# A change to a kernel

A Trainium2 kernel in Tile for eight cores. Each change is traced through the code before it is run; then its result is given, and at the end why.

## The inputs

From the reference program:

~~~python
kernel_name = 'mk_flamingo_gated_d2_seqx_r4_e2530a'
~~~

The reference program's inputs, by name, type and shape, before any split over the cores:

~~~text
x: bfloat16 [8, 112, 256]
ctx_1024: bfloat16 [8, 375, 256]
g_xattn: bfloat16 [2]
g_ffn: bfloat16 [2]
L0_xattn_Wq: bfloat16 [256, 256]
L0_xattn_Wkv: bfloat16 [256, 512]
L0_xattn_Wp: bfloat16 [256, 256]
L0_xattn_bp: bfloat16 [256]
L0_xattn_ln_g: bfloat16 [16]
L0_xattn_ln_b: bfloat16 [16]
L0_ffn_weight: bfloat16 [256, 256]
L0_ffn_aux_weight1: bfloat16 [256, 256]
L0_ffn_aux_weight2: bfloat16 [256, 256]
L0_ffn_bias: bfloat16 [256]
L1_xattn_Wq1: bfloat16 [256, 512]
L1_xattn_Wk1: bfloat16 [256, 512]
L1_xattn_Wv1: bfloat16 [256, 512]
L1_xattn_Wk2: bfloat16 [256, 512]
L1_xattn_Wv2: bfloat16 [256, 512]
L1_xattn_Wo: bfloat16 [512, 256]
L1_xattn_bo: bfloat16 [256]
L1_ffn_gate_w: bfloat16 [8, 256]
L1_ffn_gate_up_proj: bfloat16 [8, 2048, 256]
L1_ffn_down_proj: bfloat16 [8, 256, 1024]
~~~

## The kernel

This version passes the check below.

~~~python
import concourse.bass as bass
from concourse import mybir
BF = mybir.dt.bfloat16
F16 = mybir.dt.float16
F32 = mybir.dt.float32
A = mybir.ActivationFunctionType
OP = mybir.AluOpType
X = mybir.AxisListType.X
GROUP = [list(range(8))]
EPS = 1e-5
ALL = ("core_a", "core_b", "hbm")
T, C = 112, 375
PARTS = ((0, 160), (160, 96))
CAP = 384
CHUNKS = ((0, 1), (0, 1), (0, 2), (0, 2), (1, 3), (1, 3), (2, 3), (2, 3))
LIMITS = (128, 256, 384, 256, 128)
def input_shard_spec():
    return {
        "x": (ALL, None, None),
        "ctx_1024": (ALL, None, None),
        "L1_ffn_gate_up_proj": (ALL, None, None),
        "L1_ffn_down_proj": (ALL, None, None),
    }
def kernel(tc, ins, outs):
    nc = tc.nc
    out = outs[0]
    with (
        tc.sbuf_pool(name="w", bufs=1) as wp,
        tc.sbuf_pool(name="sb", bufs=1) as sp,
        tc.sbuf_pool(name="rot", bufs=3) as rp,
        tc.psum_pool(name="ps", bufs=1) as pp,
    ):
        n_ps = [0]
        wide = tc.psum_pool(name="wide", bufs=1)
        s_pool = [(wide.__enter__(), 2)]
        def psum(tag, shape, dt=F32):
            n_ps[0] += 1
            pool = s_pool[0][0] if tag == "s" else pp
            bufs = {"s": s_pool[0][1], "st": 3}.get(tag, 1)
            return pool.tile(shape, dt, tag=tag, name=f"{tag}{n_ps[0]}", bufs=bufs)
        def sb(name, shape, dt=BF):
            return sp.tile(shape, dt, name=name, tag=name)
        def load(t, src):
            nc.sync.dma_start(out=t, in_=src)
        def rows(key):
            return ins[key].rearrange("(k p) n -> p k n", p=128)
        def wload(key, n):
            t = wp.tile([128, ins[key].shape[0] // 128, n], BF, name=key + "_t", tag=key)
            load(t[:], rows(key))
            return t
        def row(ap):
            return ap.rearrange("(o n) -> o n", o=1)
        ctx_t = sb("ctx_t", [125, 3, 256])
        load(ctx_t[:], ins["ctx_1024"][0].rearrange("(c p) f -> p c f", p=125))
        wk0 = wp.tile([128, 2, 256], BF, name="wk0", tag="wk0")
        load(wk0[:], rows("L0_xattn_Wkv")[:, :, 0:256])
        wq = wload("L0_xattn_Wq", 256)
        x_t = sb("x_t", [T, 256])
        load(x_t[:], ins["x"][0])
        fa1 = wload("L0_ffn_aux_weight1", 256)
        fw = wload("L0_ffn_weight", 256)
        fa2 = wload("L0_ffn_aux_weight2", 256)
        grow = sb("grow", [1, 2, 16])
        load(grow[:, 0, :], row(ins["L0_xattn_ln_g"]))
        load(grow[:, 1, :], row(ins["L0_xattn_ln_b"]))
        wv0 = wp.tile([128, 2, 256], BF, name="wv0", tag="wv0")
        load(wv0[:], rows("L0_xattn_Wkv")[:, :, 256:512])
        gates = sb("gates", [1, 4])
        load(gates[:, 0:2], row(ins["g_xattn"]))
        load(gates[:, 2:4], row(ins["g_ffn"]))
        bias = sb("bias", [1, 3, 256])
        load(bias[:, 0, :], row(ins["L0_xattn_bp"]))
        load(bias[:, 1, :], row(ins["L1_xattn_bo"]))
        load(bias[:, 2, :], row(ins["L0_ffn_bias"]))
        wpj = wload("L0_xattn_Wp", 256)
        wk2 = wload("L1_xattn_Wk2", 512)
        wv2 = wload("L1_xattn_Wv2", 512)
        wq1 = wload("L1_xattn_Wq1", 512)
        wk1 = wload("L1_xattn_Wk1", 512)
        wv1 = wload("L1_xattn_Wv1", 512)
        gun = wp.tile([128, 16, 256], BF, name="gun", tag="gun")
        for z in range(2):
            load(
                gun[:, 8 * z : 8 * z + 8, :],
                ins["L1_ffn_gate_up_proj"][0, 1024 * z : 1024 * (z + 1), :].rearrange("(i p) h -> p i h", p=128),
            )
        wo = wload("L1_xattn_Wo", 256)
        dnn = wp.tile([128, 2, 1024], BF, name="dnn", tag="dnn")
        load(dnn[:], ins["L1_ffn_down_proj"][0].rearrange("(k p) i -> p k i", p=128))
        gw = sb("gw", [8, 256])
        load(gw[:], ins["L1_ffn_gate_w"][:, :])
        order = tc.manual_schedule(
            engines={mybir.EngineType.PE, mybir.EngineType.Activation, mybir.EngineType.DVE}
        )
        order.__enter__()
        pool_order = tc.manual_schedule(engines={mybir.EngineType.Pool})
        pool_order.__enter__()
        ident = sb("ident", [128, 128])
        nc.gpsimd.memset(ident[:], 0.0)
        nc.gpsimd.affine_select(
            out=ident[:], in_=ident[:], compare_op=OP.not_equal, fill=1.0, base=0,
            pattern=[[-1, 128]], channel_multiplier=1,
        )
        nc.scalar.preload_act_table_set("natural_log_exp_and_others")
        identh = sb("identh", [128, 128], F16)
        epsc = sb("epsc", [128, 1], F32)
        nc.vector.memset(epsc[:], EPS)
        mhalf = sb("mhalf", [128, 1], F32)
        nc.vector.memset(mhalf[:], -0.5)
        ones = sb("ones", [128, 128])
        nc.vector.memset(ones[:], 1.0)
        p_dve = nc.vector.partition_id()
        own = bass.ds(p_dve, 1)
        q_nat = sb("q_nat", [T, 16, 32], F16)
        nc.vector.memset(q_nat[:], 0.0)
        k_nat = sb("k_nat", [125, 3, 16, 32], F16)
        nc.vector.memset(k_nat[:], 0.0)
        nc.vector.memset(k_nat[:, :, :, 16:17], 0.25)
        nc.gpsimd.tensor_copy(identh[:], ident[:])
        gro = sb("gro", [1, 2, 4, 32])
        nc.gpsimd.memset(gro[:], 0.0)
        nc.gpsimd.memset(gro[:, 0, :, 16:17], 1.0)
        cen = sb("cen", [128, 2, 256])
        nc.gpsimd.memset(cen[:], -1.0 / 256)
        for k in range(2):
            nc.gpsimd.affine_select(
                out=cen[:, k, :], in_=cen[:, k, :], compare_op=OP.not_equal, fill=1.0 - 1.0 / 256, base=128 * k,
                pattern=[[-1, 256]], channel_multiplier=1,
            )
        def warm_pe(n, tag="o"):
            p = psum(tag, [128, 4, 128])
            for _ in range(n):
                nc.tensor.matmul(p[:], ident[:], ident[:].unsqueeze(1).broadcast_to([128, 4, 128]), start=True, stop=True)
        def ln_stats(src, name, on_act=False):
            st = rp.tile([T, 6], F32, tag="ln_st", name=name + "_st")
            nc.vector.bn_stats(st[:], src)
            mv = rp.tile([T, 2], F32, tag="ln_mv", name=name + "_mv")
            nc.vector.bn_aggr(mv[:], st[:])
            rs = rp.tile([T, 1], F32, tag="ln_rs", name=name + "_rs")
            ve = rp.tile([T, 1], F32, tag="ln_ve", name=name + "_ve")
            if on_act:
                nc.scalar.activation(ve[:], mv[:, 1:2], A.Ln, bias=epsc[0:T, :])
                nc.scalar.activation(rs[:], ve[:], A.Exp, scale=-0.5)
            else:
                nc.vector.tensor_scalar_add(ve[:], mv[:, 1:2], EPS)
                nc.gpsimd.tensor_tensor(rs[:], ve[:], mhalf[0:T, :], op=OP.pow)
            return mv, rs
        def transpose2(dst, src, dt, idt, tag="st"):
            p = psum(tag, [128, 2, T], dt)
            for k in range(2):
                nc.tensor.transpose(p[:, k, :], src[:, k * 128 : (k + 1) * 128], idt[0:T, 0:T])
            nc.vector.tensor_copy(dst, p[:])
        def centre(key, src, mu, eng0, eng1):
            mb = sb("mb" + key, [128, 2, 16], F16)
            eng0.tensor_scalar(mb[:], mu[:], 1.0 / 16, None, op0=OP.mult)
            wc = sb("wc" + key, [128, 2, 16, 16], F16)
            for k, eng in enumerate((eng0, eng1)):
                eng.tensor_tensor(
                    wc[:, k], src[:, k, :].rearrange("p (h d) -> p h d", d=16),
                    mb[:, k, :].unsqueeze(2).broadcast_to([128, 16, 16]), op=OP.subtract,
                )
            return wc
        def sumsq(src_ps, np_, nch, name):
            sq = sb(name + "_sq", [np_, nch, 256], F32)
            nc.scalar.activation(sq[:], src_ps, A.Square)
            ss = sb(name + "_ss", [np_, nch * 16], F32)
            nc.vector.reduce_sum(ss[:], sq[:].rearrange("p c (h d) -> p (c h) d", d=16), axis=X)
            return ss
        def rstd(ss, np_, nch, name):
            ve = sb(name + "_ve", [np_, nch * 16], F32)
            nc.scalar.activation(ve[:], ss[:], A.Ln, bias=epsc[0:np_, :], scale=1.0 / 16)
            rs = sb(name + "_rs", [np_, nch * 16], F32)
            nc.scalar.activation(rs[:], ve[:], A.Exp, scale=-0.5)
            return rs
        def head_scale(dst, src_ps, rs, np_, nch):
            for c in range(nch):
                nc.vector.tensor_tensor(
                    dst[:, c], src_ps[:, c, :].rearrange("p (h d) -> p h d", d=16),
                    rs[:, c * 16 : (c + 1) * 16].unsqueeze(2).broadcast_to([np_, 16, 16]), op=OP.mult,
                )
        wcT = sb("wcT", [128, 2, 256])
        wa1T = sb("wa1T", [128, 2, 256])
        w012 = sb("w012", [128, 2, 256])
        def fold(step, eng, tag="s"):
            lhs, rhs, dst = ((fw, cen, wcT), (fa1, wcT, wa1T), (wa1T, fa2, w012))[step]
            p = psum(tag, [128, 2, 256])
            for m in range(2):
                for k in range(2):
                    nc.tensor.matmul(
                        p[:, m, :], lhs[:, k, m * 128 : (m + 1) * 128], rhs[:, k, :], start=(k == 0), stop=(k == 1)
                    )
            eng(dst[:], p[:])
        warm_pe(2)
        ctxT = sb("ctxT", [128, 2, C])
        for k in range(2):
            pt = psum("st", [128, 3, 128], BF)
            for c in range(3):
                nc.tensor.transpose(pt[:, c, 0:125], ctx_t[:, c, k * 128 : (k + 1) * 128], ident[0:125, 0:125])
            nc.scalar.copy(ctxT[:, k, :].rearrange("p (c f) -> p c f", c=3), pt[:, :, 0:125])
        warm_pe(2)
        muk = sb("muk", [128, 2, 16], F32)
        nc.vector.reduce_sum(muk[:], wk0[:].rearrange("p k (h d) -> p k h d", d=16), axis=X)
        wkc = centre("k", wk0, muk, nc.vector, nc.gpsimd)
        for z in range(2):
            nc.gpsimd.tensor_copy(gro[:, z, :, 0:16], grow[:, z, :].unsqueeze(1).broadcast_to([1, 4, 16]))
        mvx, rsx = ln_stats(x_t[:], "lnx", True)
        v0 = sb("v0", [125, 3, 16, 17], F16)
        nc.gpsimd.memset(v0[:, :, :, 16:17], 1.0)
        kpa = psum("s", [125, 2, 256])
        kpq = psum("s", [125, 2, 512])
        kpb, qp = kpq[:, 0:1, 0:256], kpq[0:T, 1:2, 0:256]
        for c in range(3):
            for k in range(2):
                nc.tensor.matmul(
                    kpa[:, c, :] if c < 2 else kpb[:, 0, :], ctxT[:, k, c * 125 : (c + 1) * 125],
                    wkc[:, k].rearrange("p h d -> p (h d)"), start=(k == 0), stop=(k == 1),
                )
        muq = sb("muq", [128, 2, 16], F32)
        nc.vector.reduce_sum(muq[:], wq[:].rearrange("p k (h d) -> p k h d", d=16), axis=X)
        xn = sb("xn", [T, 256], F16)
        nc.vector.tensor_scalar(xn[:], x_t[:], mvx[:, 0:1], rsx[:], op0=OP.subtract, op1=OP.mult)
        wqc = centre("q", wq, muq, nc.vector, nc.gpsimd)
        warm_pe(2)
        xnT = sb("xnT", [128, 2, T], F16)
        p = psum("st", [128, 2, T], F16)
        for k in range(2):
            nc.tensor.transpose(p[:, k, :], xn[:, k * 128 : (k + 1) * 128], identh[0:T, 0:T])
        ssa = sumsq(kpa[:], 125, 2, "ka")
        nc.scalar.copy(xnT[:], p[:])
        ssb = sumsq(kpb, 125, 1, "kb")
        fold(0, nc.scalar.copy, "o")
        for k in range(2):
            nc.tensor.matmul(
                qp[:, 0, :], xnT[:, k, :], wqc[:, k].rearrange("p h d -> p (h d)"), start=(k == 0), stop=(k == 1)
            )
        gp = psum("st", [128, 2])
        for z in range(2):
            nc.tensor.matmul(
                gp[:, z : z + 1], gro[:, z].rearrange("p a b -> p (a b)"), ones[0:1, 0:1], start=True, stop=True
            )
        gbk = sb("gbk", [128, 2], F32)
        nc.vector.tensor_copy(gbk[:], gp[:])
        gbq = sb("gbq", [128, 2], F32)
        nc.vector.tensor_scalar_mul(gbq[:], gbk[:], 4.0)
        rsa = rstd(ssa, 125, 2, "ka")
        vpa = psum("o", [125, 2, 256])
        vpb = psum("st", [125, 256])
        for c in range(3):
            for k in range(2):
                nc.tensor.matmul(
                    vpa[:, c, :] if c < 2 else vpb[:], ctxT[:, k, c * 125 : (c + 1) * 125],
                    wv0[:, k, :], start=(k == 0), stop=(k == 1),
                )
        head_scale(k_nat[:, 0:1, :, 0:16], kpa[:, 0:1, :], rsa, 125, 1)
        pf1 = []
        fold(1, lambda d, p: pf1.append((d, p)), "st")
        ssq = sumsq(qp, T, 1, "q")
        rsb = rstd(ssb, 125, 1, "kb")
        head_scale(k_nat[:, 1:2, :, 0:16], kpa[:, 1:2, :], rsa[:, 16:32], 125, 1)
        rsq = rstd(ssq, T, 1, "q")
        head_scale(k_nat[:, 2:3, :, 0:16], kpb, rsb, 125, 1)
        head_scale(q_nat[:, :, 0:16].unsqueeze(1), qp, rsq, T, 1)
        P0 = [sb(f"P0_{j}", [125, 3, 128], F16) for j in range(8)]
        P1 = [sb(f"P1_{j}", [125, 4, 128], F16) for j in range(8)]
        for t in P0 + P1:
            nc.gpsimd.memset(t[:, :, T:128], 0.0)
        identf = sb("identf", [T, T], F32)
        nc.gpsimd.tensor_copy(identf[:], ident[0:T, 0:T])
        rules = sb("rules", [1, 14])
        nc.gpsimd.memset(rules[:], 0.0)
        nc.gpsimd.memset(rules[:, 4:8], float(CAP))
        for i, n in enumerate(LIMITS):
            nc.gpsimd.memset(rules[:, 8 + i : 9 + i], -float(n))
        negs = sb("negs", [T, T])
        nc.gpsimd.memset(negs[:], -1.0)
        ovf = sb("ovf", [T, 8, 256])
        nc.gpsimd.memset(ovf[:], 0.0)
        selTa = sb("selTa", [128, CAP // 128, 8, 128])
        nc.gpsimd.memset(selTa[:, :, :, T:128], 0.0)
        dgw = sb("dgw", [T, 8, 128])
        nc.gpsimd.memset(dgw[:, :, T:128], 0.0)
        slots = sb("slots", [T, CAP], F16)
        nc.gpsimd.iota(slots[:], [[1, CAP]], base=1, channel_multiplier=0, allow_small_or_imprecise_dtypes=True)
        slotp = sb("slotp", [128, 3], F32)
        nc.gpsimd.iota(slotp[:], [[128, 3]], base=1, channel_multiplier=1, allow_small_or_imprecise_dtypes=True)
        before = sb("before", [T, T])
        rest = sb("rest", [T, T])
        for t, fill in ((before, 0.0), (rest, 1.0)):
            nc.gpsimd.memset(t[:], 1.0 - fill)
            nc.gpsimd.affine_select(
                out=t[:], in_=t[:], compare_op=OP.is_gt, fill=fill, base=0, pattern=[[1, T]], channel_multiplier=-1,
            )
        QT = sb("QT", [128, 4, T], F16)
        QM = sb("QM", [128, 4, T], F16)
        KT = sb("KT", [128, 4, C], F16)
        def affine(eng, dst, src, g):
            if eng == "v":
                nc.vector.tensor_scalar(dst, src, g[:, 0:1], g[:, 1:2], op0=OP.mult, op1=OP.add)
            else:
                nc.scalar.activation(dst, src, A.Identity, bias=g[:, 1:2], scale=g[:, 0:1])
        def k_group(i, eng):
            p = psum("st", [128, 3, 128], F16)
            for c in range(3):
                nc.tensor.transpose(
                    p[:, c, 0:125], k_nat[:, c, 4 * i : 4 * i + 4, :].rearrange("p h d -> p (h d)"), identh[0:125, 0:125]
                )
            affine(eng, KT[:, i, :].rearrange("p (c f) -> p c f", c=3), p[:, :, 0:125], gbk)
        def q_group(i):
            return q_nat[:, 4 * i : 4 * i + 4, :].rearrange("p h d -> p (h d)")
        k_group(0, "v")
        qt = psum("st", [128, 4, T], F16)
        for i in range(4):
            nc.tensor.transpose(qt[:, i, :], q_group(i), identh[0:T, 0:T])
        affine("v", QT[:, 0, :], qt[:, 0, :], gbq)
        affine("v", QT[:, 1:4, :], qt[:, 1:4, :], gbq)
        nc.scalar.copy(v0[:, 2, :, 0:16], vpb[:].rearrange("p (h d) -> p h d", d=16))
        nc.scalar.copy(*pf1[0])
        nc.scalar.copy(v0[:, 0:2, :, 0:16], vpa[:].rearrange("p c (h d) -> p c h d", d=16))
        ob = psum("o", [128, 512])
        o0 = ob[:, 0:272].rearrange("p (h d) -> p h d", d=17)
        turned_q = [ob[:, 272 + 64 * z : 272 + 64 * z + T // 2].bitcast(F16) for z in range(2)]
        def scores0(g):
            i, jj = g // 2, g % 2
            s = psum("s", [T, 2, 512])
            for j in range(2):
                r = 32 * (2 * jj + j)
                nc.tensor.matmul(
                    s[:, j, 0:C], QT[r : r + 16, i, :], KT[r : r + 16, i, :], start=True, stop=True, tile_position=(r, 0)
                )
            nc.vector.tensor_reduce(q_nat[:, 2 * g : 2 * g + 2, 16], s[:, :, 0:C], axis=X, op=OP.max, negate=True)
        def pv0(h):
            for c in range(3):
                nc.tensor.matmul(o0[:, h, :], P0[h % 8][:, c, :], v0[:, c, h, :], start=(c == 0), stop=(c == 2))
        def shifted0(h0):
            sts = [psum("st", [125, 3, T]) for _ in range(2)]
            for j in range(2):
                for c in range(3):
                    i, r = (h0 + j) // 4, 32 * ((h0 + j) % 4)
                    nc.tensor.matmul(
                        sts[j][:, c, :], KT[r : r + 17, i, c * 125 : (c + 1) * 125], QM[r : r + 17, i, :],
                        start=True, stop=True, tile_position=(r, 0),
                    )
            return sts
        def exp0(h0, sts):
            for j, st in enumerate(sts):
                nc.scalar.activation(P0[(h0 + j) % 8][:, :, 0:T], st[:], A.Exp)
        k_group(1, "a")
        k_group(2, "a")
        scores0(0)
        scores0(1)
        k_group(3, "a")
        def queries(i, eng="a", tag=None, lo=0, n=128):
            pq = psum(tag, [128, T], F16) if tag else turned_q[(i + lo // 64) % 2]
            nc.tensor.transpose(
                pq[0:n, :], q_nat[:, 4 * i : 4 * i + n // 32, :].rearrange("p h d -> p (h d)"), identh[0:T, 0:T]
            )
            affine(eng, QM[lo:n, i, :], pq[lo:n, :], gbq[lo:n])
        a0 = sb("a0", [T, 256], F16)
        a0T = sb("a0T", [128, 2, T], F16)
        def heads_out(k):
            rc = sb(f"rc0_{k}", [T, 8], F32)
            nc.vector.reciprocal(rc[:], o0[0:T, 8 * k : 8 * k + 8, 16])
            ks = slice(128 * k, 128 * k + 128)
            nc.vector.tensor_tensor(
                a0[:, ks].rearrange("p (h d) -> p h d", d=16), o0[0:T, 8 * k : 8 * k + 8, 0:16],
                rc[:].unsqueeze(2).broadcast_to([T, 8, 16]), op=OP.mult,
            )
        def heads_turn(k, tag):
            p = psum(tag, [128, T], F16)
            nc.tensor.transpose(p[:], a0[:, 128 * k : 128 * k + 128], identh[0:T, 0:T])
            nc.vector.tensor_copy(a0T[:, k, :], p[:])
        queries(0, n=64)
        scores0(2)
        queries(0, lo=64)
        scores0(3)
        sh = [shifted0(0)]
        scores0(4)
        exp0(0, sh[0])
        sh.append(shifted0(2))
        exp0(2, sh[1][:1])
        queries(1)
        scores0(5)
        exp0(3, sh[1][1:])
        sh.append(shifted0(4))
        exp0(4, sh[2])
        scores0(6)
        pv0(0)
        pv0(1)
        pv0(2)
        pv0(3)
        queries(2)
        scores0(7)
        sh.append(shifted0(6))
        exp0(6, sh[3])
        sh.append(shifted0(8))
        exp0(8, sh[4])
        queries(3, "v", "s")
        sh.append(shifted0(10))
        exp0(10, sh[5])
        pv0(4)
        pv0(5)
        pv0(6)
        pv0(7)
        heads_out(0)
        sh.append(shifted0(12))
        exp0(12, sh[6])
        sh.append(shifted0(14))
        exp0(14, sh[7])
        for h in range(8, 14):
            pv0(h)
        heads_turn(0, "s")
        nc.scalar.preload_act_table_set("exp_and_others")
        pv0(14)
        pv0(15)
        pj = psum("s", [T, 256])
        nc.tensor.matmul(pj[:], ones[0:1, 0:T], bias[:, 0, :], start=True, stop=False)
        nc.tensor.matmul(pj[:], a0T[:, 0, :], wpj[:, 0, :], start=False, stop=False)
        guT = wp.tile([128, 2, 2048], BF, name="guT", tag="guT")
        dnT = wp.tile([128, 8, 256], BF, name="dnT", tag="dnT")
        def gu_fill(z, q, eng, tag="s"):
            p = psum(tag, [128, 2, 2, 128], BF)
            for k in range(2):
                for i in range(2):
                    nc.tensor.transpose(p[:, k, i, :], gun[:, 8 * z + 2 * q + i, k * 128 : (k + 1) * 128], ident[:])
            c0 = z * 1024 + q * 256
            return lambda: eng(guT[:, :, c0 : c0 + 256].rearrange("p k (i f) -> p k i f", i=2), p[:])
        def dn_fill(q, eng, tag="s"):
            p = psum(tag, [128, 2, 256], BF)
            for i in range(2):
                for k in range(2):
                    nc.tensor.transpose(p[:, i, k * 128 : (k + 1) * 128], dnn[:, k, (2 * q + i) * 128 : (2 * q + i + 1) * 128], ident[:])
            return lambda: eng(dnT[:, 2 * q : 2 * q + 2, :], p[:])
        def k2_fill(i):
            p = psum("s", [128, C])
            for k in range(2):
                nc.tensor.matmul(p[:], wk2[:, k, i * 128 : (i + 1) * 128], ctxT[:, k, :], start=(k == 0), stop=(k == 1))
            return lambda: nc.scalar.copy(KT1[:, i, 112:487], p[:])
        def v2_fill(c):
            p = psum("s", [125, 512])
            for k in range(2):
                nc.tensor.matmul(p[:], ctxT[:, k, c * 125 : (c + 1) * 125], wv2[:, k, :], start=(k == 0), stop=(k == 1))
            return lambda: nc.scalar.copy(v1[:, 1 + c, :, 0:64], p[:].rearrange("p (h d) -> p h d", d=64))
        KT1 = sb("KT1", [128, 4, 487], F16)
        hpad = sb("hpad", [128, 2, 125], F16)
        nc.gpsimd.memset(hpad[:, :, 0:13], 0.0)
        PN = [sb(f"PN_{j}", [T, 500], F16) for j in range(8)]
        for t in PN:
            nc.gpsimd.memset(t[:, 0:13], 0.0)
        v1 = sb("v1", [125, 4, 8, 65], F16)
        nc.gpsimd.memset(v1[:, :, :, 64:65], 1.0)
        gp = psum("st", [T, 4])
        nc.tensor.matmul(gp[:], ones[0:1, 0:T], gates[:], start=True, stop=True)
        tg = sb("tg", [T, 4], F32)
        nc.scalar.activation(tg[:], gp[:], A.Tanh)
        heads_out(1)
        heads_turn(1, "st")
        nc.tensor.matmul(pj[:], a0T[:, 1, :], wpj[:, 1, :], start=False, stop=True)
        fold(2, nc.scalar.copy, "st")
        x1b = sb("x1b", [T, 256])
        nc.vector.scalar_tensor_tensor(x1b[:], pj[:], tg[:, 0:1], x_t[:], op0=OP.mult, op1=OP.add)
        _, rs1 = ln_stats(x1b[:], "ln1")
        x1 = sb("x1", [T, 256], F32)
        nc.vector.scalar_tensor_tensor(x1[:], pj[:], tg[:, 0:1], x_t[:], op0=OP.mult, op1=OP.add)
        wide.__exit__(None, None, None)
        narrow = tc.psum_pool(name="narrow", bufs=1)
        s_pool[0] = (narrow.__enter__(), 4)
        x1T = sb("x1T", [128, 2, T])
        p = psum("st", [128, 2, T], BF)
        for k in range(2):
            nc.tensor.transpose(p[:, k, :], x1b[:, k * 128 : (k + 1) * 128], ident[0:T, 0:T])
        nc.scalar.copy(x1T[:], p[:])
        fbp = psum("st", [T, 256])
        nc.tensor.matmul(fbp[:], ones[0:1, 0:T], bias[:, 2, :], start=True, stop=True)
        fbias = sb("fbias", [T, 256])
        nc.scalar.copy(fbias[:], fbp[:])
        pf = psum("st", [T, 256])
        for k in range(2):
            nc.tensor.matmul(pf[:], x1T[:, k, :], w012[:, k, :], start=(k == 0), stop=(k == 1))
        k2_0 = k2_fill(0)
        k2_0()
        k2_1 = k2_fill(1)
        k2_2 = k2_fill(2)
        gsum = sb("gsum", [8, 1], F32)
        nc.vector.reduce_sum(gsum[:], gw[:], axis=X)
        gmean = sb("gmean", [8, 1], F32)
        nc.vector.tensor_scalar_mul(gmean[:], gsum[:], 1.0 / 256)
        th = sb("th", [T, 256], F32)
        nc.vector.scalar_tensor_tensor(th[:], pf[:], rs1[:], fbias[:], op0=OP.mult, op1=OP.add)
        nc.scalar.activation(th[:], th[:], A.Tanh)
        k2_1()
        k2_2()
        gwc = sb("gwc", [8, 256], F32)
        nc.vector.tensor_scalar(gwc[:], gw[:], gmean[:], None, op0=OP.subtract)
        tgh = sb("tgh", [T, 1], F32)
        nc.vector.tensor_scalar_mul(tgh[:], tg[:, 3:4], 0.5)
        k2_fill(3)()
        gwcT = sb("gwcT", [128, 2, 8], F32)
        p = psum("st", [128, 2, 8])
        for k in range(2):
            nc.tensor.transpose(p[:, k, :], gwc[:, k * 128 : (k + 1) * 128], identf[0:8, 0:8])
        nc.scalar.copy(gwcT[:], p[:])
        v2_fill(0)()
        v2_fill(1)()
        x2 = sb("x2", [T, 256], F32)
        nc.vector.scalar_tensor_tensor(x2[:], th[:], tg[:, 2:3], x1[:], op0=OP.mult, op1=OP.add)
        mv2, rs2 = ln_stats(x2[:], "ln2")
        h2 = sb("h2", [T, 256], F16)
        nc.vector.tensor_scalar(h2[:], x2[:], mv2[:, 0:1], rs2[:], op0=OP.subtract, op1=OP.mult)
        transpose2(hpad[:, :, 13:125], h2[:], F16, identh)
        v2_2 = v2_fill(2)
        QT1 = sb("QT1", [128, 4, T], F16)
        for h in range(2):
            for w, scale in ((wq1, True), (wk1, False)):
                p = psum("st", [128, 2, T])
                for i in range(2):
                    for k in range(2):
                        nc.tensor.matmul(
                            p[:, i, :], w[:, k, (2 * h + i) * 128 : (2 * h + i + 1) * 128], hpad[:, k, 13:125],
                            start=(k == 0), stop=(k == 1),
                        )
                if scale:
                    nc.scalar.mul(QT1[:, 2 * h : 2 * h + 2, :], p[:], 0.125)
                else:
                    nc.vector.tensor_copy(KT1[:, 2 * h : 2 * h + 2, 0:T], p[:])
        v2_2()
        def own_values():
            p = psum("o", [125, 512])
            for k in range(2):
                nc.tensor.matmul(p[:], hpad[:, k, :], wv1[:, k, :], start=(k == 0), stop=(k == 1))
            return lambda: nc.scalar.copy(v1[:, 0, :, 0:64], p[:].rearrange("p (h d) -> p h d", d=64))
        a1 = sb("a1", [T, 8, 64], F16)
        o1 = {}
        fills = [lambda e, t="s", z=z, q=q: gu_fill(z, q, e, t) for q in range(4) for z in range(2)]
        fills += [lambda e, t="s", q=q: dn_fill(q, e, t) for q in range(4)]
        def scores1(h):
            i, r = h // 2, 64 * (h % 2)
            s = psum("s", [T, 512])
            nc.tensor.matmul(
                s[:, 0:487], QT1[r : r + 64, i, :], KT1[r : r + 64, i, :], start=True, stop=True, tile_position=(r, 0)
            )
            m = sb(f"nm{h}", [T, 1], F32)
            nc.vector.tensor_reduce(m[:], s[:, 0:487], axis=X, op=OP.max, negate=True)
            return s, m
        def exp1(h, s, m):
            nc.scalar.activation(PN[h][:, 13:500], s[:, 0:487], A.Exp, bias=m[:])
        def tr1(h, tag):
            st = psum(tag, [125, 4, T], F16)
            for c in range(4):
                nc.tensor.transpose(st[:, c, :], PN[h][:, 125 * c : 125 * c + 125], identh[0:T, 0:T])
            return st
        def evac1(h, st, eng):
            eng(P1[h][:, :, 0:T], st[:])
        def pv1(h):
            half = h // 4
            if half not in o1:
                o1[half] = psum("s" if half else "o", [128, 4, 65])
            for c in range(4):
                nc.tensor.matmul(o1[half][:, h % 4, :], P1[h][:, c, :], v1[:, c, h, :], start=(c == 0), stop=(c == 3))
        def heads_out1(half, between=lambda: None):
            rc = rp.tile([T, 4], F32, tag="rc1", name=f"rc1_{half}")
            nc.vector.reciprocal(rc[:], o1[half][0:T, :, 64])
            between()
            nc.vector.tensor_tensor(
                a1[:, 4 * half : 4 * half + 4, :], o1[half][0:T, :, 0:64],
                rc[:].unsqueeze(2).broadcast_to([T, 4, 64]), op=OP.mult,
            )
        a1T = sb("a1T", [128, 4, T], F16)
        def a1_turn(half):
            pa = psum("st", [128, 2, T], F16)
            for i in range(2):
                h = 4 * half + 2 * i
                nc.tensor.transpose(pa[:, i, :], a1[:, h : h + 2, :].rearrange("p h d -> p (h d)"), identh[0:T, 0:T])
            return lambda: nc.vector.tensor_copy(a1T[:, 2 * half : 2 * half + 2, :], pa[:])
        sm = [scores1(h) for h in range(4)]
        own_v = own_values()
        warm_pe(2, "st")
        ts = []
        for h in range(8):
            exp1(h, *sm[h])
            if h == 1:
                own_v()
            if h < 4:
                sm.append(scores1(h + 4))
            if h < 3:
                ts.append(tr1(h, "st"))
            elif 3 < h < 7:
                ts.append(tr1(h - 1, "s"))
            if h in (3, 4):
                warm_pe(1)
        evac1(0, ts[0], nc.vector.tensor_copy)
        ts.append(tr1(6, "st"))
        evac1(1, ts[1], nc.vector.tensor_copy)
        ts.append(tr1(7, "st"))
        for h in (2, 3, 4, 7):
            evac1(h, ts[h], nc.vector.tensor_copy)
        for h in range(5, 7):
            evac1(h, ts[h], nc.scalar.copy)
        silu = nc.scalar.preload_act_table_set("silu_and_others")
        for h in range(4):
            pv1(h)
        heads_out1(0)
        for h in range(4, 8):
            pv1(h)
        pj = psum("s", [T, 256])
        heads_out1(1, a1_turn(0))
        nc.tensor.matmul(pj[:], ones[0:1, 0:T], bias[:, 1, :], start=True, stop=False)
        for k in range(2):
            nc.tensor.matmul(pj[:], a1T[:, k, :], wo[:, k, :], start=False, stop=False)
        a1_turn(1)()
        fills.pop(0)(nc.scalar.copy)()
        for k in range(2, 4):
            nc.tensor.matmul(pj[:], a1T[:, k, :], wo[:, k, :], start=False, stop=(k == 3))
        fills.pop(0)(nc.scalar.copy)()
        late = fills.pop(0)(nc.scalar.copy)
        x3 = sb("x3", [T, 256], F32)
        nc.vector.scalar_tensor_tensor(x3[:], pj[:], tg[:, 1:2], x2[:], op0=OP.mult, op1=OP.add)
        x3T = sb("x3T", [128, 2, T], F32)
        p = psum("st", [128, 2, T])
        for k in range(2):
            nc.tensor.transpose(p[:, k, :], x3[:, k * 128 : (k + 1) * 128], identf[:])
        nc.scalar.copy(x3T[:], p[:])
        late()
        for n in range(2):
            fills.pop(0)(nc.scalar.copy)()
        mv3, rs3 = ln_stats(x3[:], "ln3")
        lg = psum("st", [T, 8])
        for k in range(2):
            nc.tensor.matmul(lg[:], x3T[:, k, :], gwcT[:, k, :], start=(k == 0), stop=(k == 1))
        pay = sb("pay", [T, 256])
        nc.vector.tensor_scalar(pay[:], x3[:], mv3[:, 0:1], rs3[:], op0=OP.subtract, op1=OP.mult)
        m8 = sb("m8", [T, 8], F32)
        nc.vector.max(m8[:], lg[:])
        chosen = sb("chosen", [T, 8])
        nc.vector.tensor_scalar(chosen[:], lg[:], m8[:, 1:2], None, op0=OP.is_ge)
        pool_order.__exit__(None, None, None)
        toks = sb("toks", [T, 8, 256])
        picks = sb("picks", [T, 8, 8])
        with tc.collective(replica_groups=GROUP, shared_outs=[picks[:], toks[:]], sems=2) as cc:
            recv = list(cc.sems)
            incs = [
                cc.remote_dma_broadcast_einops(dst[:], src[:], remote_sem=sem, repeat="R p f -> S p R f")
                for dst, src, sem in ((picks, chosen, recv[0]), (toks, pay, recv[1]))
            ]
            for dst, sem, inc in zip((picks, toks), recv, incs):
                cc.wait_inc(sem, inc, acquire=[dst[:]])
        nmid = sb("nmid", [T, 1], F32)
        nc.vector.tensor_scalar(nmid[:], m8[:, 0:1], m8[:, 1:2], -0.5, op0=OP.add, op1=OP.mult)
        nmr = sb("nmr", [T, 1], F32)
        nc.vector.tensor_scalar(nmr[:], nmid[:], rs3[:], None, op0=OP.mult)
        lt = sb("lt", [T, 8], F32)
        keep = sb("keep", [T, 8], F32)
        nc.vector.tensor_scalar(keep[:], chosen[:], tgh[:], None, op0=OP.mult)
        cw = sb("cw", [T, 8], F32)
        engs = (nc.scalar.copy, nc.vector.tensor_copy)
        for n in range(5):
            fills.pop(0)(engs[n == 1], "o" if n == 4 else "s")()
            if n == 1:
                nc.scalar.activation(lt[:], lg[:], A.Tanh, bias=nmr[:], scale=rs3[:])
        mine = picks[:, :, own]
        incl = sb("incl", [T, 8])
        nc.vector.tensor_tensor_scan(
            incl[:], ones[0:T, 0:8], mine.rearrange("p r o -> p (r o)"), 0.0, op0=OP.mult, op1=OP.add
        )
        ppos = psum("st", [T, 8])
        nc.tensor.matmul(ppos[:], ones[0:1, 0:T], rules[:, 0:8], start=True, stop=False)
        nc.tensor.matmul(ppos[:], before[:], incl[:], start=False, stop=False)
        nc.tensor.matmul(ppos[:, 1:8], rest[:], incl[:, 0:7], start=False, stop=False)
        nc.tensor.matmul(ppos[:, 4:8], negs[:], incl[:, 7:8].broadcast_to([T, 4]), start=False, stop=True)
        past = psum("st", [1, 6])
        nc.tensor.matmul(past[:], ones[0:1, 0:1], rules[:, 8:14], start=True, stop=False)
        nc.tensor.matmul(past[:, 0:2], ones[0:T, 0:1], incl[:, 1:4:2], start=False, stop=False)
        nc.tensor.matmul(past[:, 2:5], ones[0:T, 0:1], incl[:, 7:8].broadcast_to([T, 3]), start=False, stop=False)
        nc.tensor.matmul(past[:, 3:5], negs[:, 0:1], incl[:, 3:6:2], start=False, stop=True)
        fills.pop(0)(nc.scalar.copy)()
        turned = [psum("st", [128, 4, T]) for _ in range(2)]
        posk = sb("posk", [T, 8], F32)
        nc.vector.scalar_tensor_tensor(
            posk[:].unsqueeze(2), ppos[:].unsqueeze(2), 1.0, mine, op0=OP.add, op1=OP.mult
        )
        poskh = sb("poskh", [T, 8], F16)
        nc.vector.tensor_copy(poskh[:], posk[:])
        posb = sb("posb", [128, 8, T], F16)
        for z, p in enumerate(turned):
            for r in range(4):
                nc.tensor.matmul(
                    p[:, r, :], poskh[:, 4 * z + r : 4 * z + r + 1].broadcast_to([T, 128]), identh[0:T, 0:T],
                    start=True, stop=True,
                )
            nc.scalar.copy(posb[:, 4 * z : 4 * z + 4, :], p[:])
        cnt = sb("cnt", [1, 1], mybir.dt.int32)
        nc.vector.tensor_reduce(cnt[:], past[:], axis=X, op=OP.max)
        ysend = [sb(f"ysend{h}", [T, 8, n]) for h, (_, n) in enumerate(PARTS)]
        nch = CAP // 128
        act = sb("act", [128, 8, CAP])
        ys = sb("ys", [128, nch, 256])
        def gate_up(it, xg, dst, n, tag, key):
            gt = psum("s", [128, 512])
            up = psum(tag, [128, 512])
            for z, p in enumerate((gt, up)):
                for k in range(2):
                    nc.tensor.matmul(
                        p[:, 0:n], guT[:, k, z * 1024 + it * 128 : z * 1024 + (it + 1) * 128], xg[k],
                        start=(k == 0), stop=(k == 1),
                    )
            sg = rp.tile([128, 512], BF, tag="sg", name=f"sg{key}_{it}")
            nc.scalar.activation(sg[:, 0:n], gt[:, 0:n], A.Silu)
            nc.vector.tensor_tensor(dst, up[:, 0:n], sg[:, 0:n], op=OP.mult)
        def all_tokens():
            xall = sb("xall", [128, 2, 8 * T])
            actall = sb("actall", [128, 8, 8 * T])
            n = 4 * T
            for z in range(2):
                p = psum("s", [128, 2, 4, T], BF)
                for k in range(2):
                    for r in range(4):
                        nc.tensor.transpose(p[:, k, r, :], toks[:, 4 * z + r, k * 128 : (k + 1) * 128], ident[0:T, 0:T])
                nc.vector.tensor_copy(
                    xall[:, :, z * n : (z + 1) * n].rearrange("p k (r t) -> p k r t", r=4), p[:]
                )
            for z in range(2):
                for it in range(8):
                    gate_up(
                        it, [xall[:, k, z * n : (z + 1) * n] for k in range(2)],
                        actall[:, it, z * n : (z + 1) * n], n, "s", f"all{z}",
                    )
            for r in range(8):
                y = psum("s", [T, 256])
                for it in range(8):
                    nc.tensor.matmul(
                        y[:], actall[:, it, r * T : (r + 1) * T], dnT[:, it, :], start=(it == 0), stop=(it == 7)
                    )
                nc.vector.tensor_copy(ovf[:, r, :], y[:])
        sel = sb("sel", [T, 8, CAP])
        xs = [psum("st", [128, 512]), psum("o", [128, 512])]
        ranks = [2, 6, 0, 1, 7, 3, 4, 5]
        for r in ranks:
            lo, hi = 128 * CHUNKS[r][0], 128 * CHUNKS[r][1]
            if r == ranks[0]:
                lo, hi = 0, CAP
            nc.vector.tensor_scalar(sel[:, r, lo:hi], slots[:, lo:hi], posk[:, r : r + 1], None, op0=OP.is_equal)
            for k in range(2):
                nc.tensor.matmul(
                    xs[k][:, lo:hi], toks[:, r, k * 128 : (k + 1) * 128], sel[:, r, lo:hi],
                    start=(r == ranks[0]), stop=(r == ranks[-1]),
                )
        over = nc.values_load(
            cnt[:],
            engines=[
                mybir.EngineType.PE, mybir.EngineType.Activation, mybir.EngineType.DVE, mybir.EngineType.Pool,
            ],
            min_val=0, max_val=8 * T,
        )
        with tc.If(over > 0):
            fills[0](nc.scalar.copy)()
            all_tokens()
        def turned_sel(c):
            at = [r for r in range(8) if CHUNKS[r][0] <= c < CHUNKS[r][1]]
            r0, r1 = at[0], at[-1] + 1
            nc.vector.tensor_scalar(
                selTa[:, c, r0:r1, 0:T], posb[:, r0:r1, :], slotp[:, c : c + 1], None, op0=OP.is_equal
            )
        turned_sel(0)
        turned_sel(1)
        xg = [sb(f"xg{k}", [128, CAP]) for k in range(2)]
        nc.scalar.copy(xg[0][:], xs[0][:, 0:CAP])
        nc.vector.tensor_copy(xg[1][:], xs[1][:, 0:CAP])
        turned_sel(2)
        fills.pop(0)(nc.scalar.copy)()
        nc.vector.scalar_tensor_tensor(cw[:], lt[:], 1.0, keep[:], op0=OP.add, op1=OP.mult)
        for it in range(8):
            gate_up(it, [t[:] for t in xg], act[:, it, :], CAP, "st", "")
            nc.vector.tensor_scalar(dgw[:, it, 0:T], ident[0:T, 0:T], cw[:, it : it + 1], None, op0=OP.mult)
        def down(c, y, its, part):
            c0, n = part
            for it in its:
                nc.tensor.matmul(
                    y[:, 0:n], act[:, it, 128 * c : 128 * c + 128], dnT[:, it, c0 : c0 + n],
                    start=(it == 0), stop=(it == 7),
                )
        def down_evac(eng, y, part, c):
            c0, n = part
            (nc.scalar.copy, nc.vector.tensor_copy)[eng](ys[:, c, c0 : c0 + n], y[:, 0:n])
        def second_down(c):
            y = psum("s", [128, 256])
            down(c, y, range(8), PARTS[1])
            down_evac(c // 2, y, PARTS[1], c)
        def back(h, y, r0):
            for r in (r0, r0 + 1):
                lo, hi = CHUNKS[r]
                for c in range(lo, hi):
                    nc.tensor.matmul(
                        y[:, r - r0, :], selTa[:, c, r, :], ys[:, c, PARTS[h][0] : sum(PARTS[h])],
                        start=(c == lo), stop=(c == hi - 1),
                    )
        yp = [psum("st", [128, 256]) for _ in range(3)]
        for c in range(2):
            down(c, yp[c], range(7), PARTS[0])
        for c in range(2):
            down(c, yp[c], [7], PARTS[0])
        for c in range(2):
            down_evac(c, yp[c], PARTS[0], c)
        down(2, yp[2], range(8), PARTS[0])
        down_evac(0, yp[2], PARTS[0], 2)
        for h in range(2):
            for r0 in (0, 2, 4, 6):
                y = psum("s" if r0 == 6 * (1 - h) else "st", [128, 2, PARTS[h][1]])
                back(h, y, r0)
                (nc.scalar.copy, nc.vector.tensor_copy)[r0 // 2 % 2](ysend[h][:, r0 : r0 + 2, :], y[0:T])
                if h == 0 and r0 == 2:
                    second_down(0)
            if h == 0:
                for c in range(1, nch):
                    second_down(c)
        with tc.If(over > 0):
            for h, (c0, n) in enumerate(PARTS):
                nc.gpsimd.tensor_copy(ysend[h][:], ovf[:, :, c0 : c0 + n])
        yrecv = [sb(f"yrecv{h}", [T, 8, n]) for h, (_, n) in enumerate(PARTS)]
        fin = [sb(f"fin{h}", [T, n]) for h, (_, n) in enumerate(PARTS)]
        full = sb("full", [T, 8, 256])
        dsts = [full[:, :, c0 : c0 + n] for c0, n in PARTS]
        with tc.collective(replica_groups=GROUP, shared_outs=[t[:] for t in yrecv] + dsts, sems=4) as cc:
            sems = list(cc.sems)
            incs = [
                cc.remote_dma_broadcast_einops(t[:], f[:], remote_sem=sem, rearrange="R P S F -> S P R F")
                for t, f, sem in zip(yrecv, ysend, sems)
            ]
            for h, (c0, n) in enumerate(PARTS):
                cc.wait_inc(sems[h], incs[h], acquire=[yrecv[h][:]])
                yo = psum("st", [128, n])
                for e in range(8):
                    nc.tensor.matmul(yo[:], dgw[:, e, :], yrecv[h][:, e, :], start=(e == 0), stop=(e == 7))
                nc.vector.tensor_tensor(fin[h][:], yo[0:T], x3[:, c0 : c0 + n], op=OP.add)
                incs.append(
                    cc.remote_dma_broadcast_einops(dsts[h], fin[h][:], remote_sem=sems[2 + h], repeat="R p f -> S p R f")
                )
            for h in range(2):
                cc.wait_inc(sems[2 + h], incs[2 + h], acquire=[dsts[h]])
        nc.sync.dma_start(out=out[:, :, :].rearrange("r p f -> p r f"), in_=full[:])
        order.__exit__(None, None, None)
        narrow.__exit__(None, None, None)
~~~

## The check

Each version is built for the chip and then run in the instruction-level simulator with its race detector on. The run must end, and the outputs must be finite and agree with the reference within bounds. A version can fail by a data race, a semaphore race, a deadlock, NaN or inf, wrong values, a read of memory that it has not written, or a refusal by the build. The simulator fills memory that was never written with NaN and refuses most reads of bytes that still belong to an earlier tile. Tile gives a tile its slot at its first write; tiles of one tag take their slots in the order in which the code first writes them, while other ready work may be reordered; a deadlock over slots is found when the kernel is built.

## Change 1, to the kernel above

~~~diff
--- before.py
+++ after.py
@@ -131,12 +131,13 @@
             p = psum(tag, [128, 4, 128])
             for _ in range(n):
                 nc.tensor.matmul(p[:], ident[:], ident[:].unsqueeze(1).broadcast_to([128, 4, 128]), start=True, stop=True)
-        def ln_stats(src, name, on_act=False):
+        def ln_stats(src, name, on_act=False, rs=None):
             st = rp.tile([T, 6], F32, tag="ln_st", name=name + "_st")
             nc.vector.bn_stats(st[:], src)
             mv = rp.tile([T, 2], F32, tag="ln_mv", name=name + "_mv")
             nc.vector.bn_aggr(mv[:], st[:])
-            rs = rp.tile([T, 1], F32, tag="ln_rs", name=name + "_rs")
+            if rs is None:
+                rs = rp.tile([T, 1], F32, tag="ln_rs", name=name + "_rs")
             ve = rp.tile([T, 1], F32, tag="ln_ve", name=name + "_ve")
             if on_act:
                 nc.scalar.activation(ve[:], mv[:, 1:2], A.Ln, bias=epsc[0:T, :])
@@ -613,49 +614,54 @@
         fills.pop(0)(nc.scalar.copy)()
         late = fills.pop(0)(nc.scalar.copy)
         x3 = sb("x3", [T, 256], F32)
-        nc.vector.scalar_tensor_tensor(x3[:], pj[:], tg[:, 1:2], x2[:], op0=OP.mult, op1=OP.add)
+        for k in range(2):
+            nc.vector.scalar_tensor_tensor(
+                x3[:, k * 128 : (k + 1) * 128], pj[:, k * 128 : (k + 1) * 128], tg[:, 1:2],
+                x2[:, k * 128 : (k + 1) * 128], op0=OP.mult, op1=OP.add,
+            )
         x3T = sb("x3T", [128, 2, T], F32)
-        p = psum("st", [128, 2, T])
-        for k in range(2):
-            nc.tensor.transpose(p[:, k, :], x3[:, k * 128 : (k + 1) * 128], identf[:])
-        nc.scalar.copy(x3T[:], p[:])
+        for k in range(2):
+            p = psum("st", [128, T])
+            nc.tensor.transpose(p[:], x3[:, k * 128 : (k + 1) * 128], identf[:])
+            nc.scalar.copy(x3T[:, k, :], p[:])
         late()
+        note = sb("note", [T, 10])
+        chosen, rs3 = note[:, 0:8], note[:, 8:10].bitcast(F32)
+        mv3, _ = ln_stats(x3[:], "ln3", rs=rs3)
+        lg = psum("st", [T, 8])
+        for k in range(2):
+            nc.tensor.matmul(lg[:], x3T[:, k, :], gwcT[:, k, :], start=(k == 0), stop=(k == 1))
         for n in range(2):
             fills.pop(0)(nc.scalar.copy)()
-        mv3, rs3 = ln_stats(x3[:], "ln3")
-        lg = psum("st", [T, 8])
-        for k in range(2):
-            nc.tensor.matmul(lg[:], x3T[:, k, :], gwcT[:, k, :], start=(k == 0), stop=(k == 1))
         pay = sb("pay", [T, 256])
-        nc.vector.tensor_scalar(pay[:], x3[:], mv3[:, 0:1], rs3[:], op0=OP.subtract, op1=OP.mult)
+        nc.vector.tensor_scalar(pay[:], x3[:], mv3[:, 0:1], None, op0=OP.subtract)
         m8 = sb("m8", [T, 8], F32)
         nc.vector.max(m8[:], lg[:])
-        chosen = sb("chosen", [T, 8])
-        nc.vector.tensor_scalar(chosen[:], lg[:], m8[:, 1:2], None, op0=OP.is_ge)
+        nc.vector.tensor_scalar(chosen, lg[:], m8[:, 1:2], None, op0=OP.is_ge)
         pool_order.__exit__(None, None, None)
         toks = sb("toks", [T, 8, 256])
-        picks = sb("picks", [T, 8, 8])
+        picks = sb("picks", [T, 8, 10])
         with tc.collective(replica_groups=GROUP, shared_outs=[picks[:], toks[:]], sems=2) as cc:
             recv = list(cc.sems)
             incs = [
                 cc.remote_dma_broadcast_einops(dst[:], src[:], remote_sem=sem, repeat="R p f -> S p R f")
-                for dst, src, sem in ((picks, chosen, recv[0]), (toks, pay, recv[1]))
+                for dst, src, sem in ((picks, note, recv[0]), (toks, pay, recv[1]))
             ]
             for dst, sem, inc in zip((picks, toks), recv, incs):
                 cc.wait_inc(sem, inc, acquire=[dst[:]])
         nmid = sb("nmid", [T, 1], F32)
         nc.vector.tensor_scalar(nmid[:], m8[:, 0:1], m8[:, 1:2], -0.5, op0=OP.add, op1=OP.mult)
         nmr = sb("nmr", [T, 1], F32)
-        nc.vector.tensor_scalar(nmr[:], nmid[:], rs3[:], None, op0=OP.mult)
+        nc.vector.tensor_scalar(nmr[:], nmid[:], rs3, None, op0=OP.mult)
         lt = sb("lt", [T, 8], F32)
         keep = sb("keep", [T, 8], F32)
-        nc.vector.tensor_scalar(keep[:], chosen[:], tgh[:], None, op0=OP.mult)
+        nc.vector.tensor_scalar(keep[:], chosen, tgh[:], None, op0=OP.mult)
         cw = sb("cw", [T, 8], F32)
         engs = (nc.scalar.copy, nc.vector.tensor_copy)
         for n in range(5):
             fills.pop(0)(engs[n == 1], "o" if n == 4 else "s")()
             if n == 1:
-                nc.scalar.activation(lt[:], lg[:], A.Tanh, bias=nmr[:], scale=rs3[:])
+                nc.scalar.activation(lt[:], lg[:], A.Tanh, bias=nmr[:], scale=rs3)
         mine = picks[:, :, own]
         incl = sb("incl", [T, 8])
         nc.vector.tensor_tensor_scan(
@@ -708,12 +714,17 @@
         def all_tokens():
             xall = sb("xall", [128, 2, 8 * T])
             actall = sb("actall", [128, 8, 8 * T])
+            scaled = sb("scaled", [T, 8, 256])
+            for r in range(8):
+                nc.vector.tensor_scalar(
+                    scaled[:, r, :], toks[:, r, :], picks[:, r, 8:10].bitcast(F32), None, op0=OP.mult
+                )
             n = 4 * T
             for z in range(2):
                 p = psum("s", [128, 2, 4, T], BF)
                 for k in range(2):
                     for r in range(4):
-                        nc.tensor.transpose(p[:, k, r, :], toks[:, 4 * z + r, k * 128 : (k + 1) * 128], ident[0:T, 0:T])
+                        nc.tensor.transpose(p[:, k, r, :], scaled[:, 4 * z + r, k * 128 : (k + 1) * 128], ident[0:T, 0:T])
                 nc.vector.tensor_copy(
                     xall[:, :, z * n : (z + 1) * n].rearrange("p k (r t) -> p k r t", r=4), p[:]
                 )
@@ -737,7 +748,10 @@
             lo, hi = 128 * CHUNKS[r][0], 128 * CHUNKS[r][1]
             if r == ranks[0]:
                 lo, hi = 0, CAP
-            nc.vector.tensor_scalar(sel[:, r, lo:hi], slots[:, lo:hi], posk[:, r : r + 1], None, op0=OP.is_equal)
+            nc.vector.tensor_scalar(
+                sel[:, r, lo:hi], slots[:, lo:hi], posk[:, r : r + 1], picks[:, r, 8:10].bitcast(F32),
+                op0=OP.is_equal, op1=OP.mult,
+            )
             for k in range(2):
                 nc.tensor.matmul(
                     xs[k][:, lo:hi], toks[:, r, k * 128 : (k + 1) * 128], sel[:, r, lo:hi],
~~~

### Trace

1. Hunks in order.
- `ln_stats` takes an optional `rs`; the rotating `ln_rs` tile is made only if none is passed.
- `x3` is written in two column halves.
- `x3T` goes through two "st" PSUM tiles `[128, T]` instead of one `[128, 2, T]`.
- New SBUF tile `note` `[T, 10]` bf16: columns 0:8 are `chosen`, columns 8:10 viewed as F32 are `rs3`.
- The ln3 statistics and the `lg` matmuls move ahead of two `fills`.
- `pay` loses the `rs3` factor.
- `picks` grows to `[T, 8, 10]` and the broadcast sends `note`.
- `all_tokens` gains `scaled` `[T, 8, 256]`.
- `sel` gets a second scalar, `picks[:, r, 8:10].bitcast(F32)`, with `op1=OP.mult`.

2. `rs` as a passed view. `rs3 = note[:, 8:10].bitcast(F32)` has two bf16 elements, 4 bytes, hence shape `[T, 1]` F32. It starts at byte 16 of a 20-byte row. Is it aligned? 16 is a multiple of 4, and the row of 10 bf16 elements is 5 words, so the partition step converts exactly. In `ln_stats`, `on_act` is False, so `nc.gpsimd.tensor_tensor(rs[:], ve[:], mhalf[0:T, :], op=OP.pow)` writes it. All three operands are SBUF F32 `[T, 1]`, so GpSimd's lack of PSUM access is not touched. The other calls (lnx, ln1, ln2) pass no `rs` and keep their tile.

3. Who writes all 20 bytes of `note` before the broadcast reads them? Bytes 16..19 come from the Pool pow. Bytes 0..15 come from `nc.vector.tensor_scalar(chosen, lg[:], m8[:, 1:2], None, op0=OP.is_ge)`, 8 bf16 values. Both precede the collective in the code, and both are views of the one tile that `src[:]` reads, so Tile's dependencies cover both producers. No byte stays unwritten. The two writers touch disjoint bytes, so nothing between these two writes needs ordering.

4. The halves of `x3`. k=0 writes columns 0..127, k=1 writes 128..255, with `pj` and `x2` sliced alike. Each has one PSUM input, `pj`, with `x2` and `tg` in SBUF, so the limit of one PSUM tensor input on VectorE is kept. The slices cover 256 columns. `bn_stats` reads all of them after both on the same engine, with Tile's waits.

5. Slots of "st" (three). Earlier holders, `ts[6]`, `ts[7]` and the two `pa`, are evacuated before this point in the DVE and ACT orders. The new sequence is p0, p1, `lg`, `ppos`, `past`, `turned[0]`, `turned[1]`, `xs[0]`. Taken as a ring: p0=a, p1=b, lg=c, ppos=a, past=b, turned0=c, turned1=a, xs0=b.
- `ppos` needs p0's copy to `x3T[:, 0, :]`, early on ACT.
- `past` needs p1's copy, likewise early.
- turned0 needs the last reader of `lg`, the Tanh into `lt` at `n == 1`. That stands in ACT's order before the remaining fill copies and before the `posb` copies.
- turned1 needs `posk`'s read of `ppos`; `poskh`, which feeds the matmul, already follows it.
- xs0 needs `cnt`'s read of `past`, which is before the first `sel` on DVE.
No slot waits on a later instruction.

6. Fixed engine orders around the move. PE: transpose 0, transpose 1, `lg` k=0, `lg` k=1, then the two fills' transposes. ACT: x3T copy 0, copy 1, late's copy, the two fill copies. DVE: x3 halves, bn_stats, bn_aggr, add, pay, max, chosen. `lg` k=0 waits for ACT copy 0, which waits only for transpose 0. The `late` transposes were issued before x3T and its "s" tile is drained after copy 1. Could a fill's "s" slot need a later copy? The order of the "s" tiles and of their drains relative to each other is unchanged, and each drain is ahead of the next fill on ACT. There is no cycle. `fills` pops are still 1+1+1+2+5+1 = 11 of 12, and the last is taken before `gate_up`.

7. `x3T` pieces: `[128, T]` F32 is 448 bytes, one bank. Two transposes go into separate tiles, and `identf` is F32 like `x3`. Each copy reads its own bank.

8. `picks` layout. `mine = picks[:, :, own]` now steps 10 per rank; `own` is a core number 0..7, so it never reaches columns 8..9. The `p r o -> p (r o)` view has o of size 1, giving step 10, count 8. Destination per rank is 20 bytes at 20R: 0, 20, ..., 140, total 160, matching the tile. Source `[T, 10]` agrees with `repeat="R p f -> S p R f"`. The semaphores stay `recv[0]` and `recv[1]`, with increments taken from the same calls.

9. Does the fp32 pattern in a bf16 tile make trouble? The low half of an F32 `rs` may look like a bf16 NaN: eight exponent bits all ones, about 1 in 256, so several among 8*112 values. The broadcast has equal source and destination dtypes, so it is a plain byte copy. No arithmetic instruction reads columns 8..9 as bf16: `mine` stops at 7, `keep` uses `chosen`, and every other use goes through `.bitcast(F32)`. Whether a simulator test looks at a DMA's bytes by dtype is not printed; this stays a residual risk.

10. `sel`. For r=2 (first trip) lo,hi = 0,384; r=0 (third) 0,128; r=5 (last) 256..384. Scalars are `posk[:, r : r + 1]` F32 and `picks[:, r, 8:10].bitcast(F32)` F32; the Trainium skill's VectorE page requires two `[P, 1]` scalars to share a dtype, and they do. Byte offset 20r+16 is 36 at r=1, 156 at r=7, always a multiple of 4. Rank r's row is the sender's own rs, so it pairs with `toks[:, r, :]`. The wait on `recv[0]` with `acquire=[dst[:]]` covers the read.

11. Arithmetic. `sum_t (x3 - mean) * [slot == pos] * rs` equals the former normalized row, one nonzero term per slot. Rounding: `sel` holds rs in bf16, at most about 0.4% per token, beside roundings of equal size already in `pay` and `xg`. Unselected entries are 0 times a finite rs (variance plus EPS). `selTa`, which returns the rows, is made from `slotp` and `posb`, without rs, so the scale is applied once. The gate `lt` uses `scale=rs3` locally, as F32.

12. Overflow path. `scaled[:, r, :]` is written for r=0..7 before the transposes read it, from `toks` and the F32 rs, all inside the same If. It has bf16 dtype, matching `ident` and the BF PSUM tile. The extra 4096 bytes per partition is small; the large tiles sum to roughly 160 KiB, against about 208 KiB usable.

13. Weighing. Orders, slots, alignment, scalar dtypes and algebra all close. The riskiest new access is the F32 read of `picks[:, r, 8:10]`, closed by the pow into `note`, the broadcast of the whole `note` and `cc.wait_inc` on `picks`. Left over are the bf16-looking bytes of step 9 and the rounding of rs, neither a certain fault. The forecast is that the version passes.

Verdict before the run: it passes the check (chance of passing: 73 in 100).

### Result

The version produced NaN or inf.

~~~text
concourse.bass_interp.WorkerFailure: Worker process crashed during simulation: 4 (exit code 1), 8 (exit code 1)
Worker 4 raised bass_rust.NonfiniteError: note_928 has 1 nan elements, 0.08928571428571429%
(The other workers' errors are in this exception's `raised`, and on stderr.)
~~~

## Trying a fix

Step 9 already names the fault as a risk: the F32 halves in `note` read as bf16. The message's 1 NaN at 0.0893% is one of 112 * 10 elements of `note`, on worker 4. Both columns must hold finite bf16 values; `picks` inherits the slip.

~~~diff
--- before.py
+++ after.py
@@ -627,6 +627,7 @@
         late()
         note = sb("note", [T, 10])
-        chosen, rs3 = note[:, 0:8], note[:, 8:10].bitcast(F32)
+        chosen, rs3 = note[:, 0:8], sb("rs3", [T, 1], F32)[:]
         mv3, _ = ln_stats(x3[:], "ln3", rs=rs3)
+        nc.gpsimd.tensor_copy(note[:, 8:10], rs3.broadcast_to([T, 2]))
         lg = psum("st", [T, 8])
         for k in range(2):
@@ -718,5 +719,5 @@
             for r in range(8):
                 nc.vector.tensor_scalar(
-                    scaled[:, r, :], toks[:, r, :], picks[:, r, 8:10].bitcast(F32), None, op0=OP.mult
+                    scaled[:, r, :], toks[:, r, :], rsr[:, r : r + 1], None, op0=OP.mult
                 )
             n = 4 * T
@@ -743,4 +744,6 @@
                 nc.vector.tensor_copy(ovf[:, r, :], y[:])
         sel = sb("sel", [T, 8, CAP])
+        rsr = sb("rsr", [T, 8], F32)
+        nc.vector.tensor_copy(rsr[:], picks[:, :, 8])
         xs = [psum("st", [128, 512]), psum("o", [128, 512])]
         ranks = [2, 6, 0, 1, 7, 3, 4, 5]
@@ -750,5 +753,5 @@
                 lo, hi = 0, CAP
             nc.vector.tensor_scalar(
-                sel[:, r, lo:hi], slots[:, lo:hi], posk[:, r : r + 1], picks[:, r, 8:10].bitcast(F32),
+                sel[:, r, lo:hi], slots[:, lo:hi], posk[:, r : r + 1], rsr[:, r : r + 1],
                 op0=OP.is_equal, op1=OP.mult,
             )
~~~

Every element of `note` and `picks` is now a finite bf16 number, and both columns 8 and 9 are written. `rsr` widens column 8 exactly, so both scalars of `sel` are F32, and `sel` holds the same bf16 scale as before. The two small tiles add 64 bytes per partition, and the Pool copy follows the pow. What remains is rounding: a shift in values near the bounds, which the NaN may have hidden, and bf16 scales in the overflow arm. Chance of passing: 85 in 100.

The patched version passed the check.

The run confirms that real bf16 numbers in columns 8 and 9 of `note` cure the NaN; the patched version was not run on a chip. It only quiets the check: the F32 bytes in `note` were sound for every instruction that used them. It adds a Pool copy before the broadcast and a VectorE copy into `rsr`, and gives up the F32 scale of `scaled`, whose arm is not proven by this run. "Both columns must hold finite bf16 values" holds only for a ten-column BF tile that is sent as bf16: after the broadcast nothing reads column 9, so it could go.

## Why change 1 failed

The deciding rule comes from the message: the simulator's finiteness test took the packed float as bf16 elements. Before the change `rs3` was an F32 tile of its own, and `chosen` held only 0 and 1.

On a chip only the checker objects: source and destination share a dtype, so the broadcast casts nothing, and the printed uses of the scale bitcast it back to F32.

The trace in hindsight. Step 9 went wrong. It found the very pattern, "about 1 in 256, so several among 8*112 values", which is 896/256 = 3.5 expected, and then let "plain byte copy" settle the matter, calling the dtype test a residual risk. It assumed that only arithmetic on columns 8..9 could object. The statement of the check gave reason for doubt: it asks for finite values only of the outputs, but it lists NaN or inf as a failure of its own, beside wrong values, and `sb` declares `note` as BF. If the low halves are taken as arbitrary, the chance of no hit over eight cores is about 3%, so once a check by dtype is allowed for, failure is nearly certain. Step 13 then weighed it as not "a certain fault" beside rounding and forecast a pass.

Step 2 tested the bitcast view for alignment and shape only, not for what its bytes mean in the tile's own dtype. Step 10 misread one range: `CHUNKS[5]` is `(1, 3)`, so r=5 covers columns 128..384, not 256..384; the result did not turn on it. Steps 5, 6 and 8 hold on slots, fill counts and picks strides; the patched version keeps the two-tile `x3T` split and the moved `lg`.

To carry over. When a change packs a 4-byte float into a bf16 tile through a bitcast, ask what each half means as bf16 and multiply the NaN odds by the rows and cores, since this checker counts a NaN in the tile's bf16 elements even where the bytes are only copied, if they are copied as bf16.
